# A change to a kernel

A Trainium2 kernel in raw Bass. Each change is traced through the code before it is run; then its result is given, and at the end why.

## The inputs

From the reference program:

~~~python
kernel_name = 'mk_recurrent_d2_jaxref_r8_d5fcc0'
~~~

The reference program's inputs, by name, type and shape:

~~~text
L0_attn_x: float32 [8, 256, 128]
L0_attn_W_in: float32 [256, 128]
L0_attn_W_conv: float32 [128, 1, 4]
L0_attn_b_conv: float32 [128]
L0_attn_W_xproj: float32 [32, 128]
L0_attn_W_dt: float32 [128, 128]
L0_attn_b_dt: float32 [128]
L0_attn_A_log: float32 [128, 16]
L0_attn_ln_gamma: float32 [128]
L0_attn_ln_beta: float32 [128]
L0_attn_W_out: float32 [128, 128]
L0_attn_b_out: float32 [128]
L0_ffn_Wr: float32 [128, 8]
L0_ffn_br: float32 [8]
L0_ffn_ln_g: float32 [128]
L0_ffn_ln_b: float32 [128]
L0_ffn_W1: float32 [8, 128, 512]
L0_ffn_b1: float32 [8, 512]
L0_ffn_W2: float32 [8, 512, 128]
L0_ffn_b2: float32 [8, 128]
L1_attn_in_proj_w: float32 [512, 128]
L1_attn_conv_w: float32 [256, 1, 4]
L1_attn_conv_b: float32 [256]
L1_attn_x_proj_w: float32 [192, 64]
L1_attn_dt_proj_w: float32 [256, 16]
L1_attn_dt_proj_b: float32 [256]
L1_attn_A_log: float32 [256, 16]
L1_attn_Dskip: float32 [256]
L1_attn_out_proj_w: float32 [128, 256]
L1_ffn_w_router: float32 [128, 8]
L1_ffn_w_gating: float32 [128, 8]
L1_ffn_w_gate: float32 [8, 128, 512]
L1_ffn_w_up: float32 [8, 128, 512]
L1_ffn_w_down: float32 [8, 512, 128]
~~~

## The kernel

This version passes the check below. Parts that the changes do not touch are left out, as marked.

~~~python
import concourse.bass as bass
from concourse import mybir
from contextlib import ExitStack
F32 = mybir.dt.float32
F32R = mybir.dt.float32r
BF16 = mybir.dt.bfloat16
ALU = mybir.AluOpType
ACT = mybir.ActivationFunctionType
AXX = mybir.AxisListType.X
B, L, D = 8, 256, 128
NB = 2
T = NB * L
PAIRS = B // NB
TT = T // 128
E, FT = 8, 4
UNITS = E * FT
N = 16
KC = 4
J1 = 2
C1 = J1 * N
RING = 4
HIDS = 3
ROWS = 4
CWR = 2
LATE = 6
LAG0, LAG1 = 2, 3
GROUP = 4
GATE_TEMP = 0.1
EPS = 1e-5
BIG = 2.0 ** 100
V0 = dict(conv=0, bconv=4, bdt=5, alog=6, gam=22, bet=23, lng=24, lnb=25, b1=26)
V0_COLS = 26 + UNITS
V1 = dict(conv=0, bconv=8, bdt=10, alog=12, dskip=44)
V1_COLS = 46
HEAD0 = {6: "stat1", 7: "var1", 9: "xn", 10: "stat2", 11: "xnT var2", 12: "xin", 13: "logits xf tap1", 14: "lmax tap2",
         15: "lexp xfT tap3", 16: "th pick", 17: "xs prob", 18: "onehot", 19: "z", 20: "zx", 22: "dt", 23: "row", 24: "rest",
         25: "less ln"}
HEAD1 = {6: "stat1", 7: "var1", 9: "xn", 11: "xnT", 12: "xi0", 13: "logits", 14: "lmax", 15: "lexp",
         16: "xs0 z0 tz0", 17: "sz0 xi1", 19: "xs1", 20: "row0", 21: "z1 tz1 soft1", 22: "sz1",
         24: "dt0 soft2", 25: "row1 rest0 soft3", 26: "dt1 less0", 27: "cwT rest1", 28: "less1 ln", 29: "xr"}
XW_SLOT = 30
CHUNKS0 = [int(1.4 * c) for c in range(N)]
CHUNKS1 = [c if c < 8 else c - 1 for c in range(C1)]
SUM_LAG0, SUM_LAG1 = 5, 3
PRODS = 3
PAIR = 2
ENTRIES = C1 // PAIR
SUMS1 = [max(CHUNKS1[PAIR * e + PAIR - 1] + SUM_LAG1, LATE + 1) for e in range(ENTRIES)]
SUMS1 = [max(at, CHUNKS1[N - 1] + SUM_LAG1 + 2) if PAIR * e >= N else at for e, at in enumerate(SUMS1)]
FINISH_Y0 = CHUNKS1[N - 1] + SUM_LAG1 + 1
TAIL0 = {27: "y", 28: "yn1", 29: "yn2", 30: "yn", 31: "ynT s"}
EARLY = dict(ident=128, vec0=V0_COLS, w_in0=2 * D, w_r0=E, w_dt0=D, w_row0=96, iota=TT * E, vec1=V1_COLS)
LATER = dict(w_out0=D, w_in1=2 * J1 * 128, w_r1=2 * E, w_row1=J1 * 96, w_out1=J1 * D)
SETUP_DVE = 11
DVE0, DVE1, POOL0, POOL1, ACT0, ACT1 = 15, 10, 8, 0, 2, 4
def now(slots, u):
    if isinstance(slots, dict):
        return slots.get(u, "").split()
    return [c for c, at in enumerate(slots) if at == u]
def steps(slots):
    return " ".join(slots.values()).split()
def tile_of(step):
    digits = [c for c in step if c.isdigit()]
    return int(digits[0]) if digits else 0
def sums(chunks, lag, u):
    return [q for q in range(len(chunks) // GROUP) if chunks[GROUP * q + GROUP - 1] + lag == u]
FIRST = steps(HEAD0)[:steps(HEAD0).index("onehot") + 1]
BETWEEN = {0: "z zx", 1: "dt", 2: "row rest", 3: "less ln"}
SPLIT_AFTER = ["xfT", "prob"]
SPLIT_SLOTS = [0, 1, 5, 7, 8, 9]
BEHIND = 4
# ... lines 72 to 75 left out
    def __init__(self, sem, per0, per1, start):
        self.sem, self.per0, self.per1, self.start = sem, per0, per1, start
    def at0(self, i, n):
        return i * self.per0 + n + self.start
    def at1(self, i, n):
        return i * self.per1 + n + self.start + PAIRS * self.per0
class Chain:
    def __init__(self, eng, sem):
        self.eng, self.sem, self.base, self.i, self.per, self.n = eng, sem, 0, 0, 0, 0
    def turn(self, i, per):
        self.base, self.i, self.per, self.n = self.base + self.n, i, per, 0
    def turned(self, turns):
        assert self.n == self.per, (self.n, self.per)
        self.base, self.i, self.n = self.base + turns * self.per, 0, 0
        self.per = 0
    def __call__(self, ins):
        self.n += 1
        ins.then_inc(self.sem, 1)
        self.eng.wait_ge(self.sem, self.i * self.per + self.base + self.n)
def build(nc, x, out, x1, crow, cwrow, w):
    ctx = ExitStack()
    with ctx:
        sb = lambda name, shape, dt=F32: ctx.enter_context(nc.sbuf_tensor(name, shape, dt))
        def tiles(ap):
            return ap.rearrange("p (k d) -> p k d", k=TT)
        signals = []
        def sig(name, per0=1, per1=1, start=1):
            signals.append(Signal(ctx.enter_context(nc.semaphore(name)), per0, per1, start))
            return signals[-1]
        bank = [ctx.enter_context(nc.psum_tensor(f"bank{k}", [128, 512], F32)) for k in range(8)]
        Y_BANK, OUT_BANK, HID_BANK, UP_BANK, DX_BANK, HEAD_BANK = 0, 1, 2, 5, 6, 7
        big = sb("big", [E, E], BF16)
        brb, bout, b2 = sb("brb", [128, E]), sb("bout", [128, D]), sb("b2", [E, D])
        w_dt1 = sb("w_dt1", [64, J1 * 128])
        def parts(name, columns):
            whole = sb(name, [128, sum(columns.values())])
            ends = [sum(list(columns.values())[:k + 1]) for k in range(len(columns))]
            return whole, {part: whole[:, end - columns[part]:end] for part, end in zip(columns, ends)}
        early, part = parts("early", EARLY)
        ident, vec0, vec1, w_in0, w_r0, w_dt0, w_row0 = (part[n] for n in ("ident", "vec0", "vec1", "w_in0", "w_r0", "w_dt0", "w_row0"))
        iota = part["iota"].rearrange("p (k e) -> p k e", k=TT)
        later, part = parts("later", LATER)
        w_out0, w_in1, w_r1, w_row1 = (part[n] for n in ("w_out0", "w_in1", "w_r1", "w_row1"))
        w_out1 = part["w_out1"].rearrange("p (j d) -> p j d", j=J1)
        wh = sb("wh", [128, E, FT * 128], F32R)
        wl = sb("wl", [128, E, FT * 128], F32R)
        wd = sb("wd", [128, UNITS, D])
        wu = sb("wu", [128, E, FT * 128])
        xw = sb("xw", [128, 2, T])
        stage = xw
        negA0, negA1 = sb("negA0", [128, N]), sb("negA1", [128, J1 * N])
        half, ones = sb("half", [128, TT]), sb("ones", [128, 1])
        warm = sb("warm", [128, 1])
        idle = sb("idle", [128, 1])
        xt, xn = sb("xt", [128, TT, D]), sb("xn", [128, TT, D])
        XNP = sb("XNP", [128, NB, KC - 1 + L])
        XNT = XNP[:, :, KC - 1:]
        def xn_tile(k):
            at = KC - 1 + 128 * (k % (L // 128))
            return XNP[:, k // (L // 128), at:at + 128]
        w_cv = sb("w_cv", [128, KC - 1, J1 * 128])
        stats, mv = sb("stats", [128, TT, 6]), sb("mv", [128, TT, 2])
        veps, rstd = sb("veps", [128, TT]), sb("rstd", [128, TT])
        veps_t, rstd_t = sb("veps_t", [128, TT]), sb("rstd_t", [128, TT])
        xpad = sb("xpad", [128, 1, NB, KC - 1 + L])
        xs = sb("xs", [128, J1, T])
        sz = sb("sz", [128, J1, T])
        lg, lexp = sb("lg", [128, 2 * TT, E]), sb("lexp", [128, 2 * TT, E])
        lmax, lsum, linv = sb("lmax", [128, 2 * TT]), sb("lsum", [128, 2 * TT]), sb("linv", [128, 2 * TT])
        eq, onehot, cw = sb("eq", [128, TT, E]), sb("onehot", [128, TT, E]), sb("cw", [128, TT, E])
        ohT = sb("ohT", [E, T])
        cwT = ohT
        sp_e, sp_u = sb("sp_e", [128, J1, T]), sb("sp_u", [128, J1, T])
        sp_l, sp_x = sb("sp_l", [128, J1, T]), sb("sp_x", [128, J1, T])
        conv, th = sp_l, sp_u[:, J1 - 1, :]
        rows = sb("rows", [96, J1, T])
        XH, XL, XR = sb("XH", [128, T], F32R), sb("XL", [128, T], F32R), sb("XR", [128, T])
        ohm = sb("ohm", [E, T], BF16)
        hp = sb("hp", [128, TT])
        delta = sb("delta", [128, J1, T])
        dx = bank[DX_BANK][:, :]
        CB = sb("CB", [128, ROWS, 2, T])
        decay, state = sb("decay", [128, RING, T]), sb("state", [128, RING, T])
        drive, product = sb("drive", [128, 2, T]), sb("product", [128, PRODS + 1, T])
        addend = product[:, PRODS, :]
        xd, szm = sb("xd", [128, J1, T]), sb("szm", [128, J1, T])
        cwb = sb("cwb", [128, CWR, T])
        sg, gg, hid = sb("sg", [128, 2, T]), sb("gg", [128, 2, T]), sb("hid", [128, 2, T])
        xf, XFT, ohF = tiles(sg[:, 0, :]), sg[:, 1, :], szm[0:E, 0, :]
        yT, ynT = xd, xd[:, 1, :]
        xr, so = sb("xr", [128, TT, D]), sb("so", [128, TT, D])
        yn = so
        yfT = sb("yfT", [128, T])
        g = tg = tiles(yfT[:, :])
        early_in, br_in, late_in = sig("early_in"), sig("br_in"), sig("late_in")
        stage_in = [sig(f"stage_in{e}") for e in range(E)]
        wh_ready, wl_ready = sig("wh_ready"), sig("wl_ready")
        wd_in = [sig(f"wd_in{e}") for e in range(E)]
        wu_in = sig("wu_in")
        cv_in, cv_step, cv_ready = sig("cv_in"), sig("cv_step"), sig("cv_ready")
        setup_act, setup_dve = sig("setup_act"), sig("setup_dve")
        dve_step, pool_step, act_step = (ctx.enter_context(nc.semaphore(n)) for n in ("dve_step", "pool_step", "act_step"))
        x_in, r_in, x_out = sig("x_in", 16, 16), sig("r_in", 16, 16), sig("x_out", 16, 16)
        rows_out = sig("rows_out", 32, 32 * J1)
        cb_in = [sig(f"cb_in{k}", 16 * (N // ROWS), 32 * (C1 // ROWS)) for k in range(ROWS)]
        cw_out = sig("cw_out", 0, 16)
        cw_in = [sig(f"cw_in{k}", 0, 16 * (E // CWR)) for k in range(CWR)]
        var_ready, rstd_ready = sig("var_ready", 2, 1), sig("rstd_ready", 2, 1)
# ... lines 184 to 194 left out
        kept_ready, hp_ready = sig("kept_ready", 0, 1), sig("hp_ready", 1, 0)
        drive_ready, decay_ready = sig("drive_ready", N, C1), sig("decay_ready", N, C1)
        state_ready, state_used = sig("state_ready", N, C1), sig("state_used", N, C1)
        group_ready, summed = sig("group_ready", N // GROUP, ENTRIES), sig("summed", N // GROUP, ENTRIES)
        hid_ps, hid_ready, down_done = sig("hid_ps", UNITS, UNITS), sig("hid_ready", UNITS, UNITS, 2), sig("down_done", UNITS, UNITS, 2)
# ... lines 200 to 206 left out
        def by_batch(ap):
            return ap.rearrange("p (b l) -> p b l", b=NB)
        def use0(signal, j, step):
            return signal.sem, signal.at0(j, BANK0.index(step) + 1)
        def use1(signal, j, step):
            return signal.sem, signal.at1(j, BANK1.index(step) + 1)
        def in0(i):
            return lambda signal, n: signal.at0(i, n)
        def in1(i):
            return lambda signal, n: signal.at1(i, n)
        def over_e(ap):
            return ap.rearrange("p (k a) -> p k a", a=1).to_broadcast((128, ap.shape[1], E))
        def col0(name, k=0):
            return vec0[:, V0[name] + k:V0[name] + k + 1]
        def col1(name, k=0):
            return vec1[:, V1[name] + k:V1[name] + k + 1]
        @block.sync
        def _(sp):
            tokens = lambda ap, i: ap[i * T:i * T + T, :].rearrange("(k p) d -> p k d", p=128)
            def load_gate(e):
                if e >= 2:
                    sp.wait_ge(wl_ready.sem, wl_ready.at0(0, E + e - 1))
                if e == 0:
                    sp.wait_ge(cv_ready.sem, cv_ready.at0(0, 1))
                sp.dma_start(stage[:, e % 2, :], w["Wg"][e]).then_inc(stage_in[e].sem, 16)
            def load_wd(e, src):
                sp.dma_start(wd[:, FT * e:FT * e + FT, :], src.rearrange("(f p) d -> p f d", p=128)).then_inc(wd_in[e].sem, 16)
            def load_x(j, layer):
                at = (xn_ready.at0 if layer == 0 else xn_ready.at1)(j, 0)
                if j > 0 or layer == 1:
                    sp.wait_ge(xn_ready.sem, at)
                if layer == 1:
                    sp.wait_ge(x_out.sem, x_out.at0(j + 1, 0))
                sp.dma_start(xt[:, :, :], tokens(x if layer == 0 else x1, j)).then_inc(x_in.sem, 16)
            def load_cb0(j, c):
                if j > 0 or c >= ROWS:
                    sp.wait_ge(state_used.sem, state_used.at0(j, c - ROWS + 1))
                src = crow[j % 2, 0:1, :, c, :]
                sp.dma_start(CB[:, c % ROWS, :, :], src.to_broadcast((128, 2, T))).then_inc(cb_in[c % ROWS].sem, 16)
            def load_cb1(j, c):
                sp.wait_ge(state_used.sem, state_used.at1(j, c - ROWS + 1))
                m, n = c // N, c % N
                for h in range(2):
                    src = crow[j % 2, m:m + 1, :, N * h + n, :]
                    sp.dma_start(CB[64 * h:64 * h + 64, c % ROWS, :, :], src.to_broadcast((64, 2, T))).then_inc(cb_in[c % ROWS].sem, 16)
            def send_rows(j, layer, m):
                sp.wait_ge(*(use0(head_read, j, "row") if layer == 0 else use1(head_read, j, f"row{m}")))
                count = N if layer == 0 else 2 * N
                for k, at in enumerate((0, 64)):
                    sp.dma_start(crow[j % 2, m, k, 0:count, :], rows[at:at + count, m, :]).then_inc(rows_out.sem, 16)
                out_at = rows_out.at0 if layer == 0 else rows_out.at1
                sp.wait_ge(rows_out.sem, out_at(j, 32 * (m + 1)))
            def load_cw(j, e):
                if j > 0 or e >= CWR:
                    sp.wait_ge(xw_ready.sem, xw_ready.at1(j, e - CWR + 1))
                src = cwrow[j % 2, e:e + 1, :].to_broadcast((128, T))
                sp.dma_start(cwb[:, e % CWR, :], src).then_inc(cw_in[e % CWR].sem, 16)
            def send_cw(j):
                sp.wait_ge(*use1(head_read, j, "cwT"))
                sp.dma_start(cwrow[j % 2, :, :], cwT[:, :]).then_inc(cw_out.sem, 16)
                sp.wait_ge(cw_out.sem, cw_out.at1(j, 16))
            def send_out(i, layer):
                at = out_ready.at0 if layer == 0 else out_ready.at1
                sp.wait_ge(out_ready.sem, at(i, 1))
                sp.dma_start(tokens(x1 if layer == 0 else out, i), so[:, :, :]).then_inc(x_out.sem, 16)
            def load_residual(i, layer):
                at = out_ready.at0 if layer == 0 else out_ready.at1
                sp.wait_ge(out_ready.sem, at(i, 0))
                sp.dma_start(xr[:, :, :], tokens(x if layer == 0 else x1, i)).then_inc(r_in.sem, 16)
# ... lines 276 to 291 left out
            for i in range(PAIRS):
                last = i == PAIRS - 1
                load_x(0 if last else i + 1, int(last))
                for c in range(ROWS):
                    load_cb0(i, c)
                for u in range(UNITS):
# ... lines 298 to 321 left out
            for i in range(PAIRS):
# ... lines 323 to 327 left out
                load_cw(i, 1)
                for c in range(ROWS):
                    load_cb1(i, c)
                if i == 0:
                    sp.wait_ge(down_done.sem, down_done.at0(PAIRS, 0))
                    load_wd(E - 1, w["Wd"][E - 1])
                for u in range(UNITS):
# ... lines 335 to 339 left out
                    for step in ([] if last else now(HEAD1, u)):
                        if step == "cwT":
                            send_cw(i + 1)
                        if step in ("row0", "row1"):
                            send_rows(i + 1, 1, int(step[3]))
                    for c in now(CHUNKS1, u - 1):
                        if c + ROWS < C1:
                            load_cb1(i, c + ROWS)
                    if u % FT == 0 and u // FT + CWR < E:
                        load_cw(i, u // FT + CWR)
# ... lines 350 to 354 left out
        def _(dve):
            v = nc.vector
            step = Chain(dve, dve_step)
            def split_low(k):
                e = k % E
                src = wu[:, e, :] if k < E else stage[:, e % 2, :]
                dve.wait_ge(wh_ready.sem, wh_ready.at0(0, k + 1))
                v.tensor_tensor(wl[:, e, :], src, wh[:, e, :].bitcast(F32), ALU.subtract).then_inc(wl_ready.sem, 1)
            def row_sums(src):
                for k in range(TT):
                    last = v.bn_stats(stats[:, k, :], src[:, k, :])
                step(last)
            def variance(var, var_sig):
                v.memset(idle[:, :], 0.0)
                for k in range(TT):
                    last = v.bn_aggr(mv[:, k, :], stats[:, k, :])
                step(last)
                v.tensor_scalar(var[:, :], mv[:, :, 1], EPS, None, ALU.add).then_inc(var_sig.sem, 1)
            def normalise(dst, src, root, ready):
                for k in range(TT):
                    last = v.tensor_scalar(dst[:, k, :], src[:, k, :], mv[:, k, 0:1], root[:, k:k + 1], ALU.subtract, ALU.mult)
                last.then_inc(ready.sem, 1)
            def tap(m, k, col, ready):
                cv = by_batch(conv[:, m, :])
                ins = v.scalar_tensor_tensor(out=cv, in0=xpad[:, m, :, k:k + L], scalar=col("conv", KC * m + k),
                                             in1=cv, op0=ALU.mult, op1=ALU.add)
                if k < KC - 1:
                    step(ins)
                else:
                    ins.then_inc(ready.sem, 1)
            def rounding(m, at_u):
                dve.wait_ge(sp_u_ready.sem, at_u)
                v.scalar_tensor_tensor(out=sp_e[:, m, :], in0=sp_u[:, m, :], scalar=1.0, in1=sp_e[:, m, :],
                                       op0=ALU.subtract, op1=ALU.subtract).then_inc(sp_c_ready.sem, 1)
            def head0(name, j):
# ... lines 390 to 408 left out
                if name == "lmax":
                    dve.wait_ge(*use0(head_ps, j, "logits"))
                    br_all = brb[:, :].rearrange("p (a e) -> p a e", a=1).to_broadcast((128, TT, E))
                    step(v.tensor_tensor(lg[:, 0:TT, :], bank[HEAD_BANK][:, 0:TT * E].rearrange("p (k e) -> p k e", k=TT), br_all, ALU.add))
                    step(v.tensor_reduce(lmax[:, 0:TT], lg[:, 0:TT, :], AXX, ALU.max))
                    v.tensor_tensor(lg[:, 0:TT, :], lg[:, 0:TT, :], over_e(lmax[:, 0:TT]), ALU.subtract).then_inc(head_read.sem, 1)
                if name == "pick":
# ... lines 416 to 429 left out
                if name == "zx":
                    dve.wait_ge(*use0(head_ps, j, "z"))
                    dve.wait_ge(xs_ready.sem, xs_ready.at0(j, 1))
                    v.tensor_tensor(xs[:, 1, :], xs[:, 0, :], bank[HEAD_BANK][:, :], ALU.mult).then_inc(head_read.sem, 1)
                if name == "rest":
                    rounding(0, sp_u_ready.at0(j, 1))
            def low0(i):
                dve.wait_ge(xh_ready.sem, xh_ready.at0(i, 1))
                v.tensor_tensor(XL[:, :], XFT[:, :], XH[:, :].bitcast(F32), ALU.subtract).then_inc(xl_ready.sem, 1)
                dve.wait_ge(*use0(head_read, i, "onehot"))
                v.tensor_scalar(ohm[:, :], ohT[:, :], 1.0, None, ALU.subtract).then_inc(ohm_ready.sem, 1)
            def form_delta(i, at, m, u, tiles_):
                dve.wait_ge(sp_l_ready.sem, at(sp_l_ready, 1))
                dve.wait_ge(sp_x_ready.sem, at(sp_x_ready, tiles_))
                dve.wait_ge(decay_ready.sem, at(decay_ready, 0))
                v.tensor_tensor(delta[:, m, :], sp_x[:, m, :], sp_l[:, m, :], ALU.add).then_inc(delta_ready.sem, 1)
                form_dx(at, m, u, 0)
            def form_dx(at, m, u, drives):
                dve.wait_ge(delta_ready.sem, at(delta_ready, m + 1))
                dve.wait_ge(drive_ready.sem, at(drive_ready, drives))
                v.tensor_tensor(dx, delta[:, m, :], xs[:, u, :], ALU.mult).then_inc(dx_ready.sem, 1)
            def form_drive(at, c, m, tiles_):
                dve.wait_ge(dx_ready.sem, at(dx_ready, m + 1))
                dve.wait_ge(cb_in[c % ROWS].sem, at(cb_in[c % ROWS], (16 if tiles_ == 1 else 32) * (c // ROWS + 1)))
                dve.wait_ge(state_ready.sem, at(state_ready, max(c - 1, 0)))
                v.tensor_tensor(drive[:, c % 2, :], dx, CB[:, c % ROWS, 1, :], ALU.mult).then_inc(drive_ready.sem, 1)
            def scan(at, c):
                dve.wait_ge(decay_ready.sem, at(decay_ready, c + 1))
                dve.wait_ge(drive_ready.sem, at(drive_ready, c + 1))
                dve.wait_ge(state_used.sem, at(state_used, max(c - RING + 1, 0)))
                v.tensor_tensor_scan(state[:, c % RING, :], decay[:, c % RING, :], drive[:, c % 2, :], 0.0,
                                     ALU.mult, ALU.add).then_inc(state_ready.sem, 1)
            def slot0(i, u, head=None, j=None, late=None, units=True, chunks=True):
                at = in0(i)
                if u == 0 and units:
                    low0(i)
                if chunks:
                    for c in now(CHUNKS0, u - 1):
                        scan(at, c)
                if late:
                    late(u)
                if u == 0 and chunks:
                    form_delta(i, at, 0, 1, 1)
                if chunks:
                    for c in now(CHUNKS0, u):
                        form_drive(at, c, 0, 1)
                if u == LATE:
                    dve.wait_ge(mix_ps.sem, mix_ps.at0(i, 0))
                    v.tensor_copy(ohF[:, :], ohT[:, :]).then_inc(ohF_ready.sem, 1)
                    v.tensor_scalar(hp[:, :], linv[:, 0:TT], 0.5, None, ALU.mult).then_inc(hp_ready.sem, 1)
                if head is head1 and u % FT == FT - 1 and u // FT >= 1:
                    split_low(E + u // FT - 1)
                for name in now(TAIL0, u):
                    if name == "y":
                        dve.wait_ge(summed.sem, summed.at0(i, N // GROUP))
                        v.tensor_tensor(yT[:, 0, :], XR[:, :], bank[Y_BANK][:, :], ALU.add).then_inc(yT_ready.sem, 1)
                    if name == "yn1":
                        dve.wait_ge(y_ps.sem, y_ps.at0(i, 1))
                        row_sums(tiles(bank[Y_BANK][:, :]))
                    if name == "yn2":
                        variance(veps_t, tvar_ready)
                    if name == "yn":
                        dve.wait_ge(x_out.sem, x_out.at0(i, 0))
                        dve.wait_ge(trstd_ready.sem, trstd_ready.at0(i, 1))
                        normalise(yn, tiles(bank[Y_BANK][:, :]), rstd_t, yn_ready)
                    if name == "ynT":
                        dve.wait_ge(ynT_ps.sem, ynT_ps.at0(i, 1))
                        v.tensor_scalar(ynT, bank[UP_BANK][:, :], col0("gam"), col0("bet"), ALU.mult, ALU.add).then_inc(ynT_ready.sem, 1)
                    if name == "s":
                        dve.wait_ge(s_ps.sem, s_ps.at0(i, 1))
                        bo = bout[:, :].rearrange("p (a d) -> p a d", a=1).to_broadcast((128, TT, D))
                        v.tensor_tensor(so[:, :, :], tiles(bank[Y_BANK][:, :]), bo, ALU.add).then_inc(s_read.sem, 1)
                if head:
                    for name in now(HEAD0 if head is head0 else HEAD1, u):
                        head(name, j)
            def late0(i, u):
                if u == 4:
                    dve.wait_ge(tg_ready.sem, tg_ready.at0(i, 1))
                    v.scalar_tensor_tensor(out=g[:, :, :], in0=tg[:, :, :], scalar=1.0, in1=tiles(bank[HEAD_BANK][:, :]),
                                           op0=ALU.add, op1=ALU.mult).then_inc(g_ready.sem, 1)
                if u == 5:
                    dve.wait_ge(g_ready.sem, g_ready.at0(i, 1))
                    dve.wait_ge(s_read.sem, s_read.at0(i, 1))
                    for k in range(TT):
                        last = v.scalar_tensor_tensor(out=so[:, k, :], in0=g[:, k, :], scalar=hp[:, k:k + 1], in1=so[:, k, :],
                                                      op0=ALU.mult, op1=ALU.mult)
                    last.then_inc(gated.sem, 1)
            def head1(name, j):
# ... lines 518 to 534 left out
                if name == "lmax":
                    dve.wait_ge(*use1(head_ps, j, "logits"))
                    lps = bank[HEAD_BANK][:, 0:2 * TT * E].rearrange("p (k e) -> p k e", e=E)
                    step(v.tensor_reduce(lmax[:, :], lps, AXX, ALU.max))
                    v.tensor_tensor(lg[:, :, :], lps, over_e(lmax[:, :]), ALU.subtract).then_inc(head_read.sem, 1)
                if name in ("sz0", "sz1"):
                    dve.wait_ge(tz_ready.sem, tz_ready.at1(j, m + 1))
                    v.scalar_tensor_tensor(out=sz[:, m, :], in0=sz[:, m, :], scalar=1.0, in1=bank[HEAD_BANK][:, :],
                                           op0=ALU.add, op1=ALU.mult).then_inc(head_read.sem, 1)
                if name == "soft1":
# ... lines 545 to 557 left out
            def low1(i):
                dve.wait_ge(xh_ready.sem, xh_ready.at1(i, 1))
                v.tensor_tensor(by_batch(XL[:, :]), XNT, by_batch(XH[:, :].bitcast(F32)), ALU.subtract).then_inc(xl_ready.sem, 1)
            def finish_gate(i, u):
                dve.wait_ge(tanh_ready.sem, tanh_ready.at1(i, u + 1))
                dve.wait_ge(hid_ready.sem, hid_ready.at1(i, u - 1))
                v.scalar_tensor_tensor(out=gg[:, u % 2, :], in0=sg[:, u % 2, :], scalar=1.0, in1=bank[HID_BANK + u % HIDS][:, :],
                                       op0=ALU.add, op1=ALU.mult).then_inc(gg_ready.sem, 1)
            def finish_hidden(i, u):
                dve.wait_ge(up_ps.sem, up_ps.at1(i, u + 1))
                dve.wait_ge(gg_ready.sem, gg_ready.at1(i, u + 1))
                dve.wait_ge(down_done.sem, down_done.at1(i, u - 1))
                v.tensor_tensor(hid[:, u % 2, :], gg[:, u % 2, :], bank[UP_BANK][:, :], ALU.mult).then_inc(hid_ready.sem, 1)
            def finish_y(i, m):
                dve.wait_ge(summed.sem, summed.at1(i, (m + 1) * N // PAIR))
                dve.wait_ge(kept_ready.sem, kept_ready.at1(i, 1))
                v.tensor_tensor(yT[:, m, :], xd[:, m, :], bank[Y_BANK][:, :], ALU.add).then_inc(yT_ready.sem, 1)
                if m == 1:
                    dve.wait_ge(yT_ready.sem, yT_ready.at1(i, 2))
                    dve.wait_ge(yz_ready.sem, yz_ready.at1(i, 1))
                    v.tensor_tensor(yT[:, 1, :], yT[:, 1, :], szm[:, 1, :], ALU.mult).then_inc(yz_ready.sem, 1)
            def slot1(i, u, head=None, j=None, late=None):
                at = in1(i)
                if u == 0:
                    low1(i)
                    if late is first_late:
                        split_low(2 * E - 1)
                if late:
                    late(u)
                if u >= 2:
                    finish_hidden(i, u - 2)
                if u == 0:
                    form_delta(i, at, 0, 0, J1)
                    for c in now(CHUNKS1, u):
                        form_drive(at, c, 0, J1)
                for c in now(CHUNKS1, u - 1):
                    scan(at, c)
                if u > 0:
                    for c in now(CHUNKS1, u):
                        if c == N:
                            form_dx(at, 1, 1, N)
                        form_drive(at, c, c // N, J1)
                finish_gate(i, u)
                if u == FINISH_Y0:
                    finish_y(i, 0)
                if head:
                    for name in now(HEAD1, u):
                        head(name, j)
            def late1(i, u):
                if u < 2:
                    finish_hidden(i, UNITS - 2 + u)
                if u == 2:
                    finish_y(i, 1)
                if u == 4:
                    dve.wait_ge(tg_ready.sem, tg_ready.at1(i, 1))
                    v.scalar_tensor_tensor(out=g[:, :, :], in0=tg[:, :, :], scalar=1.0, in1=tiles(bank[HEAD_BANK][:, :]),
                                           op0=ALU.add, op1=ALU.mult).then_inc(g_ready.sem, 1)
                if u == 5:
                    dve.wait_ge(g_ready.sem, g_ready.at1(i, 1))
                    dve.wait_ge(s_ps.sem, s_ps.at1(i, 1))
                    dve.wait_ge(x_out.sem, x_out.at1(i, 0))
                    v.tensor_tensor(so[:, :, :], g[:, :, :], tiles(bank[Y_BANK][:, :]), ALU.mult).then_inc(gated.sem, 1)
            first_late = lambda u: late0(PAIRS - 1, u)
            v.memset(half[:, :], -0.5).then_inc(setup_dve.sem, 1)
            v.memset(ones[:, :], 1.0).then_inc(setup_dve.sem, 1)
            v.memset(xpad[:, :, :, 0:KC - 1].rearrange("p j b l -> p (j b) l"), 0.0).then_inc(setup_dve.sem, 1)
            v.memset(XNP[:, :, 0:KC - 1], 0.0).then_inc(setup_dve.sem, 1)
            for k in range(RING):
                v.memset(by_batch(decay[:, k, :])[:, :, 0:1], 0.0).then_inc(setup_dve.sem, 1)
            for name in FIRST:
                if name == "xnT":
# ... lines 629 to 671 left out
        def _(pool):
# ... lines 673 to 677 left out
            def root(var, out_, var_at, sig_var, done):
                pool.wait_ge(sig_var.sem, var_at)
                p.tensor_tensor(out_[:, :], var[:, :], half[:, :], ALU.pow).then_inc(done.sem, 1)
            def log_less(m, at_c):
                pool.wait_ge(sp_c_ready.sem, at_c)
                p.tensor_tensor(sp_x[:, m, :], sp_x[:, m, :], sp_e[:, m, :], ALU.subtract).then_inc(sp_x_ready.sem, 1)
            def head0(name, j):
                if name in ("var1", "var2"):
                    root(veps, rstd, var_ready.at0(j, int(name[3])), var_ready, rstd_ready)
                if name == "less":
                    log_less(0, sp_c_ready.at0(j, 1))
            def head1(name, j):
                if name == "var1":
                    root(veps, rstd, var_ready.at1(j, 1), var_ready, rstd_ready)
                if name in ("less0", "less1"):
                    m = int(name[4])
                    log_less(m, sp_c_ready.at1(j, m + 1))
            def multiply1(at, c):
                pool.wait_ge(state_ready.sem, at(state_ready, c + 1))
                pool.wait_ge(cb_in[c % ROWS].sem, at(cb_in[c % ROWS], 32 * (c // ROWS + 1)))
                e = c // PAIR
                cs = CB[:, c % ROWS, 0, :]
                if c % PAIR == 0:
                    pool.wait_ge(summed.sem, at(summed, max(e - PRODS + 1, 0)))
                    p.tensor_tensor(product[:, e % PRODS, :], state[:, c % RING, :], cs, ALU.mult).then_inc(state_used.sem, 1)
                else:
                    pool.wait_ge(group_ready.sem, at(group_ready, e))
                    p.tensor_tensor(addend, state[:, c % RING, :], cs, ALU.mult).then_inc(state_used.sem, 1)
                    pool.wait_ge(state_used.sem, at(state_used, c + 1))
                    p.tensor_tensor(product[:, e % PRODS, :], product[:, e % PRODS, :], addend, ALU.add).then_inc(group_ready.sem, 1)
            def multiply(at, c, per_chunk):
                pool.wait_ge(state_ready.sem, at(state_ready, c + 1))
                pool.wait_ge(cb_in[c % ROWS].sem, at(cb_in[c % ROWS], per_chunk * (c // ROWS + 1)))
                q = c // GROUP
                cs = CB[:, c % ROWS, 0, :]
                if c % GROUP == 0:
                    pool.wait_ge(summed.sem, at(summed, max(q - 1, 0)))
                    ins = p.tensor_tensor(product[:, q % 2, :], state[:, c % RING, :], cs, ALU.mult)
                else:
                    pool.wait_ge(group_ready.sem, at(group_ready, q))
                    ins = p.tensor_tensor(addend, state[:, c % RING, :], cs, ALU.mult)
                ins.then_inc(state_used.sem, 1)
                if c % GROUP:
                    pool.wait_ge(state_used.sem, at(state_used, c + 1))
                    ins = p.tensor_tensor(product[:, q % 2, :], product[:, q % 2, :], addend, ALU.add)
                    if c % GROUP == GROUP - 1:
                        ins.then_inc(group_ready.sem, 1)
                    else:
                        step(ins)
            def fold_conv():
                pool.wait_ge(cv_in.sem, cv_in.at0(0, 16 * KC))
                pool.wait_ge(late_in.sem, late_in.at0(0, 16 * 5))
                w_x = w_in1[:, 0:J1 * 128]
                for k in range(KC - 1):
                    p.tensor_tensor(w_cv[:, k, :], w_cv[:, k, :], w_x, ALU.mult).then_inc(cv_step.sem, 1)
                pool.wait_ge(cv_step.sem, cv_step.at0(0, KC - 1))
                p.tensor_tensor(w_x, w_x, xw[:, 0, 0:J1 * 128], ALU.mult).then_inc(cv_ready.sem, 1)
            def slot0(i, u, head=None, j=None, late=None, units=True, chunks=True):
                if chunks:
                    for c in now(CHUNKS0, u - 1):
                        multiply(in0(i), c, 16)
                if late:
                    late(u)
                if "yn2" in now(TAIL0, u):
                    root(veps_t, rstd_t, tvar_ready.at0(i, 1), tvar_ready, trstd_ready)
                if head:
                    for name in now(HEAD0 if head is head0 else HEAD1, u):
                        head(name, j)
            def add_residual(i, at):
                pool.wait_ge(gated.sem, at(gated, 1))
                pool.wait_ge(r_in.sem, at(r_in, 16))
                p.tensor_tensor(so[:, :, :], so[:, :, :], xr[:, :, :], ALU.add).then_inc(out_ready.sem, 1)
            def late0(i, u):
                if u == 5:
                    add_residual(i, in0(i))
            def weigh_tokens(i, e):
                if e == 0:
                    pool.wait_ge(xr_ready.sem, xr_ready.at1(i, 1))
                pool.wait_ge(cw_in[e % CWR].sem, cw_in[e % CWR].at1(i, 16 * (e // CWR + 1)))
                pool.wait_ge(up_ps.sem, up_ps.at1(i, FT * (e - 1)))
                p.tensor_tensor(xw[:, e % 2, :], XR[:, :], cwb[:, e % CWR, :], ALU.mult).then_inc(xw_ready.sem, 1)
# ... lines 759 to 786 left out
            def late1(i, u):
                if u == 5:
                    add_residual(i, in1(i))
# ... lines 790 to 823 left out
        def _(act):
# ... lines 825 to 827 left out
            def split_high(k):
                e = k % E
                act.wait_ge(stage_in[e].sem, stage_in[e].at0(0, 16 * (k // E + 1)))
                a.activation(wh[:, e, :], wu[:, e, :] if k < E else stage[:, e % 2, :], ACT.Copy).then_inc(wh_ready.sem, 1)
            def first_tap(m, col, at_pad, at_delta):
                act.wait_ge(*at_pad)
                act.wait_ge(delta_ready.sem, at_delta)
                a.activation(by_batch(conv[:, m, :]), xpad[:, m, :, 0:L], ACT.Identity, bias=col("bconv", m),
                             scale=col("conv", KC * m)).then_inc(tap_ready.sem, 1)
            def softplus(m, bdt, at_x, at_delta, at_l):
                act.wait_ge(sp_x_ready.sem, at_x)
                act.wait_ge(delta_ready.sem, at_delta)
                step(a.activation(sp_e[:, m, :], hb[:, :], ACT.Abs, bias=bdt))
                a.activation(sp_x[:, m, :], hb[:, :], ACT.Relu, bias=bdt).then_inc(head_read.sem, 1)
                step(a.activation(sp_e[:, m, :], sp_e[:, m, :], ACT.Exp, scale=-1.0))
                act.wait_ge(sp_l_ready.sem, at_l)
                a.activation(sp_u[:, m, :], sp_e[:, m, :], ACT.Copy, bias=1.0).then_inc(sp_u_ready.sem, 1)
# ... lines 845 to 919 left out
            def hand_over0(i):
                act.wait_ge(*use0(head_read, i, "xfT"))
                act.wait_ge(hid_ps.sem, hid_ps.at0(i, 0))
                a.activation(XH[:, :], XFT[:, :], ACT.Copy).then_inc(xh_ready.sem, 1)
                act.wait_ge(yT_ready.sem, yT_ready.at0(i, 0))
                a.activation(by_batch(XR[:, :]), XNT, ACT.Copy).then_inc(xr_ready.sem, 1)
            def hand_over1(i):
                act.wait_ge(*use1(head_read, i, "xnT"))
                act.wait_ge(hid_ps.sem, hid_ps.at1(i, 0))
                a.activation(by_batch(XH[:, :]), XNT, ACT.Copy).then_inc(xh_ready.sem, 1)
            def keep(i):
                act.wait_ge(xs_ready.sem, xs_ready.at1(i, J1))
                act.wait_ge(s_ps.sem, s_ps.at1(i, 0))
                for m in range(J1):
                    a.activation(xd[:, m, :], xs[:, m, :], ACT.Identity, scale=col1("dskip", m))
                act.wait_ge(*use1(head_read, i, "z1"))
                act.wait_ge(yz_ready.sem, yz_ready.at1(i, 0))
                a.activation(szm[:, :, :], sz[:, :, :], ACT.Copy, scale=0.25).then_inc(kept_ready.sem, 1)
            def form_decay(at, c, m, negA):
                act.wait_ge(delta_ready.sem, at(delta_ready, m + 1))
                act.wait_ge(state_ready.sem, at(state_ready, max(c - RING + 1, 0)))
                a.activation(by_batch(decay[:, c % RING, :])[:, :, 1:], by_batch(delta[:, m, :])[:, :, 1:], ACT.Exp,
                             scale=negA[:, c:c + 1]).then_inc(decay_ready.sem, 1)
            def rectify(i, u):
                act.wait_ge(hid_ps.sem, hid_ps.at0(i, u + 1))
                act.wait_ge(down_done.sem, down_done.at0(i, u - 1))
                a.activation(hid[:, u % 2, :], bank[HID_BANK + u % HIDS][:, :], ACT.Relu, bias=col0("b1", u)).then_inc(hid_ready.sem, 1)
            def slot0(i, u, head=None, j=None, late=None, units=True, chunks=True):
                if u == 0 and units:
                    hand_over0(i)
                    if late:
                        late(u)
                if units:
                    rectify(i, u)
                if u == 0 and chunks:
                    for c in range(RING - 2):
                        form_decay(in0(i), c, 0, negA0)
                if chunks:
                    for c in now(CHUNKS0, u):
                        if c + RING - 2 < N:
                            form_decay(in0(i), c + RING - 2, 0, negA0)
                if u > 0 and late:
                    late(u)
                if head is head1 and u % FT == FT - 1 and u // FT >= 1:
                    split_high(E + u // FT - 1)
                if head:
                    for name in now(HEAD0 if head is head0 else HEAD1, u):
                        head(name, j)
            def late0(i, u):
                if u == 1:
                    act.wait_ge(mix_ps.sem, mix_ps.at0(i, 1))
                    a.activation(yfT[:, :], bank[OUT_BANK][:, :], ACT.Copy).then_inc(yfT_ready.sem, 1)
                if u == 3:
                    act.wait_ge(yf_ps.sem, yf_ps.at0(i, 1))
                    act.wait_ge(hp_ready.sem, hp_ready.at0(i, 1))
                    for k in range(TT):
                        last = a.activation(tg[:, k, :], bank[HEAD_BANK][:, 128 * k:128 * k + 128], ACT.Tanh, scale=hp[:, k:k + 1])
                    last.then_inc(tg_ready.sem, 1)
            def half_gate(i, u):
                act.wait_ge(hid_ps.sem, hid_ps.at1(i, u + 1))
                act.wait_ge(gg_ready.sem, gg_ready.at1(i, u - 1))
                a.activation(sg[:, u % 2, :], bank[HID_BANK + u % HIDS][:, :], ACT.Tanh, scale=0.5).then_inc(tanh_ready.sem, 1)
            def slot1(i, u, head=None, j=None, late=None):
                if u == 0:
# ... lines 984 to 1003 left out
            def late1(i, u):
                if u == 2:
                    act.wait_ge(down_done.sem, down_done.at1(i, UNITS))
                    a.activation(yfT[:, :], bank[OUT_BANK][:, :], ACT.Copy).then_inc(yfT_ready.sem, 1)
                if u == 3:
                    act.wait_ge(yf_ps.sem, yf_ps.at1(i, 1))
                    a.activation(tg[:, :, :], tiles(bank[HEAD_BANK][:, :]), ACT.Tanh, scale=0.5).then_inc(tg_ready.sem, 1)
            first_late = lambda u: late0(PAIRS - 1, u)
            act.wait_ge(early_in.sem, early_in.at0(0, 16))
# ... lines 1013 to 1052 left out
        def _(pe):
            t = nc.tensor
            hb = bank[HEAD_BANK]
            def transposes(dst, src, done):
                for k in range(TT):
                    last = t.transpose(dst[:, 128 * k:128 * k + 128], src(k), ident[:, :])
                last.then_inc(done.sem, 1)
            def head_product(rows, weights, rhs):
                dst = hb[0:rows, :] if len(rhs.shape) == 2 else by_batch(hb[0:rows, :])
                t.matmul(dst, weights, rhs, start=True, stop=True).then_inc(head_ps.sem, 1)
# ... lines 1063 to 1126 left out
            def three_passes(dst, e, f, stop):
                ws = slice(128 * f, 128 * f + 128)
                t.matmul(dst, wh[:, e, ws], XH[:, :], start=True, stop=False)
                t.matmul(dst, wh[:, e, ws], XL[:, :], start=False, stop=False)
                return t.matmul(dst, wl[:, e, ws], XH[:, :], start=False, stop=stop)
            def sum_entry(i, e):
                if e == 0:
                    pe.wait_ge(s_read.sem, s_read.at1(i, 0))
                    pe.wait_ge(gated.sem, gated.at1(i, 0))
                if e == N // PAIR:
                    pe.wait_ge(yT_ready.sem, yT_ready.at1(i, 1))
                pe.wait_ge(group_ready.sem, group_ready.at1(i, e + 1))
                k = e % (N // PAIR)
                t.matmul(bank[Y_BANK][:, :], ident[:, :], product[:, e % PRODS, :], start=(k == 0), stop=(k == N // PAIR - 1)).then_inc(summed.sem, 1)
            def sum_group(at, q):
                if q == 0:
                    pe.wait_ge(s_read.sem, at(s_read, 0))
                    pe.wait_ge(gated.sem, at(gated, 0))
                pe.wait_ge(group_ready.sem, at(group_ready, q + 1))
                t.matmul(bank[Y_BANK][:, :], ident[:, :], product[:, q % 2, :], start=(q == 0), stop=(q == N // GROUP - 1)).then_inc(summed.sem, 1)
            def bank_free(u):
                if u >= HIDS:
                    return u - HIDS + 1
                return max(k for k in range(-HIDS, 0) if (UNITS + k) % HIDS == u) + 1
            def hidden0(i, u):
                e, f = u // FT, u % FT
                dst = bank[HID_BANK + u % HIDS][:, :]
                if u == 0:
                    pe.wait_ge(xl_ready.sem, xl_ready.at0(i, 1))
                if f == 0:
                    pe.wait_ge(wl_ready.sem, wl_ready.at0(0, e + 1))
                pe.wait_ge(hid_ready.sem, hid_ready.at0(i, bank_free(u)))
                three_passes(dst, e, f, False)
                if u == 0:
                    pe.wait_ge(ohm_ready.sem, ohm_ready.at0(i, 1))
                t.matmul(dst, big[:, e:e + 1].to_broadcast((E, 128)), ohm[:, :], start=False, stop=True).then_inc(hid_ps.sem, 1)
            def gate1(i, u):
                e, f = u // FT, u % FT
                if u == 0:
                    pe.wait_ge(xl_ready.sem, xl_ready.at1(i, 1))
                if f == 0:
                    pe.wait_ge(wl_ready.sem, wl_ready.at0(0, E + e + 1))
                pe.wait_ge(gg_ready.sem, gg_ready.at1(i, bank_free(u)))
                three_passes(bank[HID_BANK + u % HIDS][:, :], e, f, True).then_inc(hid_ps.sem, 1)
            def down0(i, u):
                if u == 0:
                    pe.wait_ge(yfT_ready.sem, yfT_ready.at0(i, 0))
                if u % FT == 0:
                    pe.wait_ge(wd_in[u // FT].sem, wd_in[u // FT].at0(0, 16))
                pe.wait_ge(hid_ready.sem, hid_ready.at0(i, u + 1))
                t.matmul(bank[OUT_BANK][:, :], wd[:, u, :], hid[:, u % 2, :], start=(u == 0), stop=False).then_inc(down_done.sem, 1)
            def slot0(i, u, head=None, j=None, late=None, units=True, chunks=True):
                at = in0(i)
                if u == 0 and late:
                    late(u)
                hidden0(i, u)
                if u > 0 and late:
                    late(u)
                if u >= LAG0:
                    down0(i, u - LAG0)
                for q in sums(CHUNKS0, SUM_LAG0, u):
                    sum_group(at, q)
                for name in now(TAIL0, u):
                    if name == "y":
                        pe.wait_ge(yT_ready.sem, yT_ready.at0(i, 1))
                        transposes(bank[Y_BANK], lambda k: yT[:, 0, 128 * k:128 * k + 128], y_ps)
                    if name == "yn":
                        pe.wait_ge(yn_ready.sem, yn_ready.at0(i, 1))
                        transposes(bank[UP_BANK], lambda k: yn[:, k, :], ynT_ps)
                    if name == "s":
                        pe.wait_ge(ynT_ready.sem, ynT_ready.at0(i, 1))
                        for k in range(TT):
                            last = t.matmul(bank[Y_BANK][:, 128 * k:128 * k + 128], ynT[:, 128 * k:128 * k + 128], w_out0[:, :],
                                            start=True, stop=True)
                        last.then_inc(s_ps.sem, 1)
                if head:
                    for name in now(HEAD0 if head is head0 else HEAD1, u):
                        head(name, j)
            def transpose_mixture(at, last_read):
                pe.wait_ge(yfT_ready.sem, at(yfT_ready, 1))
                pe.wait_ge(head_read.sem, last_read)
                transposes(hb, lambda k: yfT[:, 128 * k:128 * k + 128], yf_ps)
            def late0(i, u):
                if u < LAG0:
                    down0(i, UNITS - LAG0 + u)
                if u == LAG0 - 1:
                    pe.wait_ge(ohF_ready.sem, ohF_ready.at0(i, 1))
                    t.matmul(bank[OUT_BANK][:, :], b2[:, :], ohF[:, :], start=False, stop=True).then_inc(mix_ps.sem, 1)
                if u == 3:
                    transpose_mixture(in0(i), head_read.at0(PAIRS, 0) + len(BANK1) if i is PAIRS - 1 else head_read.at0(i + 2, 0))
            def up1(i, u):
                e, f = u // FT, u % FT
                if f == 0:
                    pe.wait_ge(xw_ready.sem, xw_ready.at1(i, e + 1))
                if u == 0:
                    pe.wait_ge(wu_in.sem, wu_in.at0(0, 16 * E))
                pe.wait_ge(hid_ready.sem, hid_ready.at1(i, u))
                t.matmul(bank[UP_BANK][:, :], wu[:, e, 128 * f:128 * f + 128], xw[:, e % 2, :], start=True, stop=True).then_inc(up_ps.sem, 1)
            def down1(i, u):
                if u == 0:
                    pe.wait_ge(yfT_ready.sem, yfT_ready.at1(i, 0))
                if u % FT == 0:
                    pe.wait_ge(wd_in[u // FT].sem, wd_in[u // FT].at0(0, 32))
                pe.wait_ge(hid_ready.sem, hid_ready.at1(i, u + 1))
                ins = t.matmul(bank[OUT_BANK][:, :], wd[:, u, :], hid[:, u % 2, :], start=(u == 0), stop=(u == UNITS - 1))
                ins.then_inc(down_done.sem, 1)
# ... lines 1233 to 1291 left out
CONSTS = {
# ... lines 1293 to 1297 left out
def program(nc, x, out, w):
    x1 = nc.dram_tensor("x1", (B * L, D), F32, kind="Internal").ap()
    crow = nc.dram_tensor("crow", (2, J1, 2, 2 * N, T), F32, kind="Internal").ap()
    cwrow = nc.dram_tensor("cwrow", (2, E, T), F32, kind="Internal").ap()
    build(nc, x, out, x1, crow, cwrow, w)
def kernel(**inputs):
# ... lines 1304 to 1317 left out
    c["iota"] = np.tile(np.arange(E, dtype=np.float32), (128, TT))
# ... lines 1319 to 1349 left out
    x = nc.dram_tensor("x_dram", (B * L, D), F32, kind="ExternalInput").ap()
    w = {}
    for name, (shape, dt) in CONSTS.items():
        arrays[name + "_dram"] = np.ascontiguousarray(c[name])
        assert arrays[name + "_dram"].shape == shape, name
        w[name] = nc.dram_tensor(name + "_dram", shape, dt, kind="ExternalInput").ap()
    out = nc.dram_tensor("out_dram", (B * L, D), F32, kind="ExternalOutput").ap()
# ... lines 1357 to 1360 left out
~~~

## The check

Each version is built for the chip and then run in the instruction-level simulator with its race detector on. The run must end, and the outputs must be finite and agree with the reference within bounds. A version can fail by a data race, a semaphore race, a deadlock, NaN or inf, wrong values, a read of memory that it has not written, or a refusal by the build. The simulator fills memory that was never written with NaN and refuses most reads of bytes that still belong to an earlier tile.

## Change 1, to the kernel above

~~~diff
--- before.py
+++ after.py
@@ -19,7 +19,7 @@
 J1 = 2
 C1 = J1 * N
 RING = 4
-HIDS = 3
+HIDS = 2
 ROWS = 4
 CWR = 2
 LATE = 6
@@ -103,7 +103,7 @@
             signals.append(Signal(ctx.enter_context(nc.semaphore(name)), per0, per1, start))
             return signals[-1]
         bank = [ctx.enter_context(nc.psum_tensor(f"bank{k}", [128, 512], F32)) for k in range(8)]
-        Y_BANK, OUT_BANK, HID_BANK, UP_BANK, DX_BANK, HEAD_BANK = 0, 1, 2, 5, 6, 7
+        Y_BANK, OUT_BANK, HID_BANK, DRIVE_BANK, UP_BANK, DX_BANK, HEAD_BANK = 0, 1, 2, 4, 5, 6, 7
         big = sb("big", [E, E], BF16)
         brb, bout, b2 = sb("brb", [128, E]), sb("bout", [128, D]), sb("b2", [E, D])
         w_dt1 = sb("w_dt1", [64, J1 * 128])
@@ -156,7 +156,8 @@
         dx = bank[DX_BANK][:, :]
         CB = sb("CB", [128, ROWS, 2, T])
         decay, state = sb("decay", [128, RING, T]), sb("state", [128, RING, T])
-        drive, product = sb("drive", [128, 2, T]), sb("product", [128, PRODS + 1, T])
+        drive = bank[DRIVE_BANK][:, :]
+        product = sb("product", [128, PRODS + 1, T])
         addend = product[:, PRODS, :]
         xd, szm = sb("xd", [128, J1, T]), sb("szm", [128, J1, T])
         cwb = sb("cwb", [128, CWR, T])
@@ -451,13 +452,13 @@
             def form_drive(at, c, m, tiles_):
                 dve.wait_ge(dx_ready.sem, at(dx_ready, m + 1))
                 dve.wait_ge(cb_in[c % ROWS].sem, at(cb_in[c % ROWS], (16 if tiles_ == 1 else 32) * (c // ROWS + 1)))
-                dve.wait_ge(state_ready.sem, at(state_ready, max(c - 1, 0)))
-                v.tensor_tensor(drive[:, c % 2, :], dx, CB[:, c % ROWS, 1, :], ALU.mult).then_inc(drive_ready.sem, 1)
+                dve.wait_ge(state_ready.sem, at(state_ready, c))
+                v.tensor_tensor(drive, dx, CB[:, c % ROWS, 1, :], ALU.mult).then_inc(drive_ready.sem, 1)
             def scan(at, c):
                 dve.wait_ge(decay_ready.sem, at(decay_ready, c + 1))
                 dve.wait_ge(drive_ready.sem, at(drive_ready, c + 1))
                 dve.wait_ge(state_used.sem, at(state_used, max(c - RING + 1, 0)))
-                v.tensor_tensor_scan(state[:, c % RING, :], decay[:, c % RING, :], drive[:, c % 2, :], 0.0,
+                v.tensor_tensor_scan(state[:, c % RING, :], decay[:, c % RING, :], drive, 0.0,
                                      ALU.mult, ALU.add).then_inc(state_ready.sem, 1)
             def slot0(i, u, head=None, j=None, late=None, units=True, chunks=True):
                 at = in0(i)
@@ -584,16 +585,18 @@
                         split_low(2 * E - 1)
                 if late:
                     late(u)
+                for k, c in enumerate(now(CHUNKS1, u - 1)):
+                    if k > 0:
+                        form_drive(at, c, c // N, J1)
+                    scan(at, c)
                 if u >= 2:
                     finish_hidden(i, u - 2)
                 if u == 0:
                     form_delta(i, at, 0, 0, J1)
                     for c in now(CHUNKS1, u):
                         form_drive(at, c, 0, J1)
-                for c in now(CHUNKS1, u - 1):
-                    scan(at, c)
                 if u > 0:
-                    for c in now(CHUNKS1, u):
+                    for c in now(CHUNKS1, u)[:1]:
                         if c == N:
                             form_dx(at, 1, 1, N)
                         form_drive(at, c, c // N, J1)
~~~

### Trace

1. The hunks, in order.
 - `HIDS` goes from 3 to 2. It feeds `HID_BANK + u % HIDS` (PE, ACT, DVE) and `bank_free`.
 - Bank 4 gets the name `DRIVE_BANK`. Hidden units keep banks 2 and 3.
 - `drive` moves from a two-slot SBUF tensor to one PSUM bank. `product` keeps its shape.
 - `form_drive` waits `at(state_ready, c)` instead of `max(c - 1, 0)`, and writes the single `drive`.
 - `scan` reads that single `drive`.
 - `slot1` on the vector engine runs the scans before `finish_hidden`, forms the drive of a second chunk between two scans, and forms only the first chunk of slot u at the old place.

2. Bank map. `HID_BANK + u % 2` gives 2 and 3. Y is 0, OUT 1, drive 4, UP 5, dx 6, HEAD 7. All printed hidden-bank accesses (`three_passes`, `rectify`, `half_gate`, `finish_gate`) use `u % HIDS`. Bank 4 is touched only by the vector engine in the printed lines, so no two engines meet there. `T` = 512 fp32 = 2048 bytes, exactly one bank.

3. Operand legality. `form_drive` reads `dx` (PSUM) and `CB` (SBUF) and writes fp32 to PSUM. The scan reads `decay` (SBUF) and `drive` (PSUM) and writes `state` in SBUF. The Trainium skill's PSUM page allows a VectorE instruction one tensor input from PSUM and 4-byte writes. Each instruction has one such input. VectorE writes ignore the accumulate bits, and no matmul targets bank 4, so the values are plain fp32 as before.

4. Can one drive buffer be overwritten before its scan has read it? `form_drive(c)` waits for c finished scans, so `scan(c-1)` has completed. `scan(c)` waits `at(drive_ready, c + 1)`. Both directions carry a semaphore. At c = 0 of a new pair, `at(state_ready, 0)` equals all scans of the previous pair; for layer 1, pair 0, `at1` includes `PAIRS * per0`, all layer 0 scans.

5. That stricter wait sits on the engine that performs the scan, so every `scan(c-1)` must be issued before `form_drive(c)`. Layer 0: `CHUNKS0` = 0,1,2,4,5,7,8,9,11,12,14,15,16,18,19,21, all distinct. Slot 1: scan 0, then drive 1. Slot 4: `now(…, 3)` is empty, drive 3 forms, and scan 2 was issued in slot 3. Slot 22: scan 15. No slot forms a drive ahead of the scan it waits for.

6. Layer 1: `CHUNKS1` = 0..7, then 7,8,...,30; chunks 7 and 8 share 7.
 - Slot 0: `now(…, -1)` is empty; drive 0 forms after `form_delta`. Slot 1: scan 0, drive 1.
 - Slot 7: scan 6, then `[7, 8][:1]` forms drive 7 only.
 - Slot 8: scan 7 (k = 0); k = 1 forms drive 8, waiting for 8 scans, then scan 8; later drive 9.
 - Slot 15: scan 15 (chunk 15 is at 14), then c = 16 is first in its list, so `form_dx(at, 1, 1, N)` runs after 16 drives.
 - Slot 30: scan 30, drive 31. Slot 31: scan 31.
 Each chunk gets one drive and one scan, in order, so the counts `C1` and `N` hold.

7. Does the delayed drive 8 still find `CB`? `load_cb1(8)` is issued in SP slot 5 and waits for 5 `state_used`. `load_cb1(12)`, which overwrites slot 0, waits `at1(j, 9)`: `multiply1` of chunk 8, which waits for scan 8, which waits for drive 8. The read is finished before the load. `form_dx` for m = 1 waits for 16 `drive_ready`, so `dx` is not replaced under drive 15.

8. `bank_free` with two banks. u = 0: k = -2 gives -1. u = 1: k = -1 gives 0. u >= 2: u - 1. Layer 0 u = 2 waits for one unit, unit 0 in bank 2. Middle u = 17: 16 units, 0..15, and unit 15 used bank 3. Last u = 31: 30 units, 0..29, and unit 29 used bank 3. Pair i >= 1, u = 0: -1 leaves units to 30 done, the user of bank 2. With `hid_ready` start 2 the smallest value is 1. The old formula reached -2 for u = 2, so the new indices are no lower for `gg_ready` either, whose declaration is left out.

9. Layer 0 to layer 1: `gate1(0, 0)` writes bank 2, last read by `rectify(3, 30)`. Its wait on `gg_ready` does not cover ACT, but `xl_ready` does: `low1` waits for `xh_ready`, incremented by `hand_over1` behind `rectify` on ACT, a strict FIFO. Does FIFO cover completion? The `xh_ready` increment sits on the activation of `hand_over1`, issued behind `rectify` 30 and 31 on ACT, so it covers both, and units 30 and 31 had banks 2 and 3 under the old modulus too (30 % 3 = 0, 31 % 3 = 1). The pairing of banks across this boundary is therefore identical, with the same chain.

10. Deadlock from fewer hidden banks, layer 0. `hidden0(u)` now needs `rectify(u-2)`. In the same PE slot `down0(u-2)` already waits for that increment; only `hidden0(u)` and `late(u)` lie between. `rectify(u-2)` needs `hidden0(u-2)` and the down product of unit u-4, both in PE slot u-2 or before. ACT late work in slots 1 and 3 comes after its `rectify` and waits on PE late work of the same slot. At u = 3, `hidden0` needs `rectify(1)`, ahead of ACT's wait on `mix_ps`. No cycle.

11. Layer 1. `gate1(u)` needs gg of unit u-2, from DVE slot u-2. That slot needs `half_gate(u-2)`, fed by `gate1(u-2)`, and `finish_hidden(u-4)`, fed by `up1(u-4)`. PE's `slot1` is left out; with `LAG1 = 3` suggesting the down product of u-3, `up1(u-4)` must precede slot u for the passing kernel to progress. The order inside the slot is not visible.

12. Scans now precede `finish_hidden(u-2)`. What can hold a scan? `decay` of chunk c: in layer 0 it is produced two chunks ahead; ACT's `slot1` is left out, but `form_decay` itself waits only for delta and for `state_ready` c-3. `state_used` c-3: `multiply1(c-4)`. For c = 10 in slot 10 that is chunk 6, e = 3, waiting for `summed` 1, entry 0 at `SUMS1[0]` = max(1+3, 7) = 7. PE slot 7 needs hidden units of about 5, finished by DVE slot 7. For c = 24 in slot 24: chunk 20, e = 10, `summed` 8, entry 7 at slot 17. Three or more slots of slack remain before `finish_hidden(u-2)`.

13. Could `weigh_tokens` in front of the multiplies close a loop? It waits for `up_ps` 4(e-1), i.e. `up1(4e-5)`, which needs `finish_hidden(4e-6)` in DVE slot 4e-4. The needed multiply trails the scan by four chunks, so a loop needs token weighing about three slots early. Its placement is left out; nothing printed shows such a loop.

14. Neighbours in the moved block: scans touch `state`, `decay`, `drive`; `finish_hidden` touches `hid`, `gg`, bank 5. They share no bytes, and no wait was dropped: each function carries its own.

15. Weighing. No certain fault appears. The riskiest new access is the overwrite of the single bank-4 `drive`, above all at chunks 7 and 8; `dve.wait_ge(state_ready.sem, at(state_ready, c))` with the interleaved scan loop closes it. The remaining risk is a deadlock through unprinted slot orders. The forecast is that the version passes.

Verdict before the run: it passes the check (chance of passing: 86 in 100).

### Result

The version passed the check. It also gave the right result on a Trainium2 chip.

## Why change 1 passed

A near version deadlocked:

~~~text
DeadlockException: Deadlock detected!
simulate(): machine quiescent with 12 timeline(s) still parked — deadlock:
  Core 0: DVE waits for an instruction of its own.
  The program has branches, so an instruction said to be still to come may never run.
  Core 0: DVE is stuck at I-1716 (TensorTensor, kernel.py:456): state_ready (Sem170) is 72 and must be >= 73. DVE I-1643 (TensorScalarPtr, kernel.py:461) adds 1 on each pass of its loop, and DVE is stuck in that loop at I-1716; 58 more instructions would add to it.
[cut]
~~~

From that version to this one:

~~~diff
--- before.py
+++ after.py
@@ -586,5 +586,7 @@
                 if late:
                     late(u)
-                for c in now(CHUNKS1, u - 1):
+                for k, c in enumerate(now(CHUNKS1, u - 1)):
+                    if k > 0:
+                        form_drive(at, c, c // N, J1)
                     scan(at, c)
                 if u >= 2:
@@ -595,5 +597,5 @@
                         form_drive(at, c, 0, J1)
                 if u > 0:
-                    for c in now(CHUNKS1, u):
+                    for c in now(CHUNKS1, u)[:1]:
                         if c == N:
                             form_dx(at, 1, 1, N)
~~~

The weak place is chunks 7 and 8 of layer 1, which both have slot 7 in `CHUNKS1`. There is now a single `drive` bank, and `form_drive` waits `at(state_ready, c)`. `drive` 8 may therefore be formed only after scan 7, which the same engine issues in slot 8.

The new code keeps that order. `now(CHUNKS1, u)[:1]` forms only `drive` 7 in slot 7. In slot 8, `for k, c in enumerate(now(CHUNKS1, u - 1))` issues scan 7, then `drive` 8 under `if k > 0`, then scan 8.

The near version formed every chunk of slot 7 before slot 8 began. Its message matches. The required 73 is `at1(0, 8)` = 8 + 1 + 4 * 16, and 72 means seven scans of layer 1 had finished. The vector engine stood at the `TensorTensor` of `form_drive`, while the scan that would raise the semaphore came later in its own stream. Without the stricter wait, the single bank would not be protected from overwrite before its scan (not run).

The deciding rule comes from the code: on an in-order engine, an instruction's wait may not need an increment issued behind it. The message confirms it. The PSUM operands also obey the skill's rules: one PSUM tensor input per VectorE instruction, and fp32 writes.

The trace in hindsight. Step 6 decided it, on the requirement set out in step 5. It lists slot 7 as `drive` 7 only and slot 8 as scan 7, `drive` 8, scan 8, which is the order the near version lacked. Recounting `CHUNKS0`, `CHUNKS1`, `bank_free`, `SUMS1` and the load of `CB` slot 0 gives the same values. Steps 11 and 13 rested on left-out code: the order inside PE `slot1`, and the place of `weigh_tokens`. Step 12 leaned on the left-out ACT `slot1` and on "about 5". The pass and the correct chip result settle those doubts about a hang for this program.

To carry over. When a two-slot buffer becomes one and its reuse wait tightens by one step, list the issue order of producer and consumer on their shared engine for every slot that holds two chunks. Each wait of one on the other must be met by an instruction issued before it on that engine.
